# Second-layer attention: query and key projections as three F32R products, with SBUF buffers shared to make room

A Trainium2 kernel in raw Bass, reviewed for correctness before it was run.

## The reference

~~~python
import numpy as np
import jax
import jax.numpy as jnp
def _softmax(x, axis=-1):
    return jax.nn.softmax(x, axis=axis)
def _gelu(x):
    return jax.nn.gelu(x, approximate=True)
def _silu(x):
    return jax.nn.silu(x)
def _sigmoid(x):
    return jax.nn.sigmoid(x)
def _layernorm(x, axis=-1, eps=1e-05):
    m = jnp.mean(x, axis=axis, keepdims=True)
    v = jnp.var(x, axis=axis, keepdims=True)
    return (x - m) / jnp.sqrt(v + eps)
def _scatter_add(tgt, idx, src, axis=0):
    return tgt.at[idx].add(src)
def _segment_sum(src, seg, n):
    return jax.ops.segment_sum(src, seg, n)
kernel_name = 'mk_seq_postln_d2_jaxref_r8_33cdae'
def setup_inputs(seed: int=0):
    np.random.seed(seed)
    _w = jnp.asarray
    def _L0_attn_setup():
        import jax, jax.numpy as jnp
        import numpy as np
        N_HEADS = 16
        D_MODEL = 128
        key = jax.random.key(seed)
        kx, kw = jax.random.split(key)
        x = jax.random.normal(kx, (2, 256, 128), dtype=jnp.float32)
        W_qkv = jax.random.normal(kw, (128, 3 * 128), dtype=jnp.float32) * 0.02
        return {'x': x, 'W_qkv': W_qkv}
    _L0_attn_in = _L0_attn_setup()
    def _L0_ffn_setup():
        import jax, jax.numpy as jnp
        import numpy as np
        H = 128
        I = 64
        E = 32
        TOP_K = 6
        N_GROUP = 8
        TOPK_GROUP = 4
        SCALE = 2.5
        N_SHARED = 2
        SI = I * N_SHARED
        B, S = (2, 128)
        key = jax.random.key(seed)
        ks = jax.random.split(key, 8)
        x = jax.random.normal(ks[0], (B, S, H), jnp.float32)
        gate_weight = jax.random.normal(ks[1], (E, H), jnp.float32) * 0.02
        e_score_correction_bias = jax.random.normal(ks[2], (E,), jnp.float32) * 0.01
        experts_gate_up = jax.random.normal(ks[3], (E, 2 * I, H), jnp.float32) * 0.02
        experts_down = jax.random.normal(ks[4], (E, H, I), jnp.float32) * 0.02
        shared_gate_w = jax.random.normal(ks[5], (SI, H), jnp.float32) * 0.02
        shared_up_w = jax.random.normal(ks[6], (SI, H), jnp.float32) * 0.02
        shared_down_w = jax.random.normal(ks[7], (H, SI), jnp.float32) * 0.02
        return {'x': x, 'gate_weight': gate_weight, 'e_score_correction_bias': e_score_correction_bias, 'experts_gate_up': experts_gate_up, 'experts_down': experts_down, 'shared_gate_w': shared_gate_w, 'shared_up_w': shared_up_w, 'shared_down_w': shared_down_w}
    _L0_ffn_in = _L0_ffn_setup()
    def _L1_attn_setup():
        import jax, jax.numpy as jnp
        import numpy as np
        D = 128
        H = 16
        HD = D // H
        ROPE_BASE = 10000.0
        EPS_RMS = 1e-08
        EPS_RENORM = 1e-08
        def rms_norm(x, scale):
            norm = jnp.mean(x * x, axis=-1, keepdims=True)
            return scale * (x * jax.lax.rsqrt(norm + EPS_RMS))
        def rope_tables(seq_len):
            inv_freq = 1.0 / ROPE_BASE ** (jnp.arange(0, HD, 2, dtype=jnp.float32) / HD)
            t = jnp.arange(seq_len, dtype=jnp.float32)
            freqs = t[:, None] * inv_freq[None, :]
            emb = jnp.concatenate([freqs, freqs], axis=-1)
            return (jnp.cos(emb), jnp.sin(emb))
        def apply_rotary(x, cos, sin):
            x1 = x[..., ::2]
            x2 = x[..., 1::2]
            x_rot = jnp.stack([-x2, x1], axis=-1).reshape(x.shape)
            return x * cos + x_rot * sin
        key = jax.random.key(seed)
        ks = jax.random.split(key, 11)
        B, L = (2, 256)
        s = 1.0 / np.sqrt(D)
        inp = {'x': jax.random.normal(ks[0], (B, L, D), dtype=jnp.float32), 'q_w': jax.random.uniform(ks[1], (D, D), jnp.float32, -s, s), 'q_b': jax.random.uniform(ks[2], (D,), jnp.float32, -s, s), 'k_w': jax.random.uniform(ks[3], (D, D), jnp.float32, -s, s), 'k_b': jax.random.uniform(ks[4], (D,), jnp.float32, -s, s), 'v_w': jax.random.uniform(ks[5], (D, D), jnp.float32, -s, s), 'v_b': jax.random.uniform(ks[6], (D,), jnp.float32, -s, s), 'o_w': jax.random.uniform(ks[7], (D, D), jnp.float32, -s, s), 'o_b': jax.random.uniform(ks[8], (D,), jnp.float32, -s, s), 'qn_scale': jnp.ones((D,), dtype=jnp.float32), 'kn_scale': jnp.ones((D,), dtype=jnp.float32)}
        return inp
    _L1_attn_in = _L1_attn_setup()
    def _L1_ffn_setup():
        import jax, jax.numpy as jnp
        import numpy as np
        DIM = 128
        HIDDEN = 384
        SCALE = 1.0 / 127.0
        def _dequant(w_int, dtype):
            return w_int.astype(dtype) * jnp.asarray(SCALE, dtype)
        key = jax.random.key(seed)
        k_x, k_g, k_u, k_d = jax.random.split(key, 4)
        x = jax.random.normal(k_x, (4, 256, DIM), dtype=jnp.float32)
        w_gate = jax.random.randint(k_g, (HIDDEN, DIM), -127, 128, dtype=jnp.int32)
        w_up = jax.random.randint(k_u, (HIDDEN, DIM), -127, 128, dtype=jnp.int32)
        w_down = jax.random.randint(k_d, (DIM, HIDDEN), -127, 128, dtype=jnp.int32)
        return {'x': x, 'w_gate': w_gate, 'w_up': w_up, 'w_down': w_down}
    _L1_ffn_in = _L1_ffn_setup()
    _d = {'L0_attn_x': _L0_attn_in['x'], 'L0_attn_W_qkv': _L0_attn_in['W_qkv'], 'L0_ffn_gate_weight': _L0_ffn_in['gate_weight'], 'L0_ffn_e_score_correction_bias': _L0_ffn_in['e_score_correction_bias'], 'L0_ffn_experts_gate_up': _L0_ffn_in['experts_gate_up'], 'L0_ffn_experts_down': _L0_ffn_in['experts_down'], 'L0_ffn_shared_gate_w': _L0_ffn_in['shared_gate_w'], 'L0_ffn_shared_up_w': _L0_ffn_in['shared_up_w'], 'L0_ffn_shared_down_w': _L0_ffn_in['shared_down_w'], 'L1_attn_q_w': _L1_attn_in['q_w'], 'L1_attn_q_b': _L1_attn_in['q_b'], 'L1_attn_k_w': _L1_attn_in['k_w'], 'L1_attn_k_b': _L1_attn_in['k_b'], 'L1_attn_v_w': _L1_attn_in['v_w'], 'L1_attn_v_b': _L1_attn_in['v_b'], 'L1_attn_o_w': _L1_attn_in['o_w'], 'L1_attn_o_b': _L1_attn_in['o_b'], 'L1_attn_qn_scale': _L1_attn_in['qn_scale'], 'L1_attn_kn_scale': _L1_attn_in['kn_scale'], 'L1_ffn_w_gate': _L1_ffn_in['w_gate'], 'L1_ffn_w_up': _L1_ffn_in['w_up'], 'L1_ffn_w_down': _L1_ffn_in['w_down']}
    _x0 = _d['L0_attn_x']
    _d['L0_attn_x'] = jax.random.normal(jax.random.fold_in(jax.random.key(seed), 1), (8, 512, 128), dtype=_x0.dtype)
    del _x0
    return _d
def reference(L0_attn_x, L0_attn_W_qkv, L0_ffn_gate_weight, L0_ffn_e_score_correction_bias, L0_ffn_experts_gate_up, L0_ffn_experts_down, L0_ffn_shared_gate_w, L0_ffn_shared_up_w, L0_ffn_shared_down_w, L1_attn_q_w, L1_attn_q_b, L1_attn_k_w, L1_attn_k_b, L1_attn_v_w, L1_attn_v_b, L1_attn_o_w, L1_attn_o_b, L1_attn_qn_scale, L1_attn_kn_scale, L1_ffn_w_gate, L1_ffn_w_up, L1_ffn_w_down):
    def _L0_attn_ref(x, W_qkv):
        import jax, jax.numpy as jnp
        import numpy as np
        N_HEADS = 16
        D_MODEL = 128
        B, N, C = x.shape
        hd = D_MODEL // N_HEADS
        qkv = x @ W_qkv
        q, k, v = jnp.split(qkv, 3, axis=-1)
        def heads(t):
            return t.reshape(B, N, N_HEADS, hd).transpose(0, 2, 1, 3)
        q, k, v = (heads(q), heads(k), heads(v))
        scores = jnp.einsum('bhnd,bhmd->bhnm', q, k) / jnp.sqrt(jnp.float32(D_MODEL))
        attn = jax.nn.softmax(scores, axis=-1)
        out = jnp.einsum('bhnm,bhmd->bhnd', attn, v)
        out = out.transpose(0, 2, 1, 3).reshape(B, N, D_MODEL)
        return out
    def _L0_ffn_ref(x, gate_weight, e_score_correction_bias, experts_gate_up, experts_down, shared_gate_w, shared_up_w, shared_down_w):
        import jax, jax.numpy as jnp
        import numpy as np
        H = 128
        I = 64
        E = 32
        TOP_K = 6
        N_GROUP = 8
        TOPK_GROUP = 4
        SCALE = 2.5
        N_SHARED = 2
        SI = I * N_SHARED
        B, S = (2, 128)
        b, s, h = x.shape
        xf = x.reshape(-1, h)
        T = xf.shape[0]
        logits = xf.astype(jnp.float32) @ gate_weight.astype(jnp.float32).T
        scores = jax.nn.sigmoid(logits)
        sfc = scores + e_score_correction_bias[None, :]
        gs = E // N_GROUP
        group_scores = sfc.reshape(T, N_GROUP, gs).max(axis=-1)
        _, gidx = jax.lax.top_k(group_scores, TOPK_GROUP)
        gmask = jnp.zeros((T, N_GROUP), bool).at[jnp.arange(T)[:, None], gidx].set(True)
        smask = jnp.repeat(gmask, gs, axis=1)
        masked = jnp.where(smask, sfc, 0.0)
        _, topk_idx = jax.lax.top_k(masked, TOP_K)
        tw = jnp.take_along_axis(scores, topk_idx, axis=1)
        tw = tw / (tw.sum(-1, keepdims=True) + 1e-20)
        tw = (tw * SCALE).astype(xf.dtype)
        combine = jnp.zeros((T, E), xf.dtype).at[jnp.arange(T)[:, None], topk_idx].add(tw)
        def expert_step(acc, inp):
            gu, dn, c = inp
            g = xf @ gu[:I].T
            u = xf @ gu[I:].T
            o = jax.nn.silu(g) * u @ dn.T
            return (acc + c[:, None] * o, None)
        routed, _ = jax.lax.scan(expert_step, jnp.zeros_like(xf), (experts_gate_up, experts_down, combine.T))
        sh = jax.nn.silu(xf @ shared_gate_w.T) * (xf @ shared_up_w.T)
        shared_out = sh @ shared_down_w.T
        return (routed + shared_out).reshape(b, s, h)
    def _L1_attn_ref(x, q_w, q_b, k_w, k_b, v_w, v_b, o_w, o_b, qn_scale, kn_scale):
        import jax, jax.numpy as jnp
        import numpy as np
        D = 128
        H = 16
        HD = D // H
        ROPE_BASE = 10000.0
        EPS_RMS = 1e-08
        EPS_RENORM = 1e-08
        def rms_norm(x, scale):
            norm = jnp.mean(x * x, axis=-1, keepdims=True)
            return scale * (x * jax.lax.rsqrt(norm + EPS_RMS))
        def rope_tables(seq_len):
            inv_freq = 1.0 / ROPE_BASE ** (jnp.arange(0, HD, 2, dtype=jnp.float32) / HD)
            t = jnp.arange(seq_len, dtype=jnp.float32)
            freqs = t[:, None] * inv_freq[None, :]
            emb = jnp.concatenate([freqs, freqs], axis=-1)
            return (jnp.cos(emb), jnp.sin(emb))
        def apply_rotary(x, cos, sin):
            x1 = x[..., ::2]
            x2 = x[..., 1::2]
            x_rot = jnp.stack([-x2, x1], axis=-1).reshape(x.shape)
            return x * cos + x_rot * sin
        B, L, _ = x.shape
        q = rms_norm(x, qn_scale) @ q_w.T + q_b
        k = rms_norm(x, kn_scale) @ k_w.T + k_b
        v = x @ v_w.T + v_b
        q = q.reshape(B, L, H, HD).transpose(0, 2, 1, 3)
        k = k.reshape(B, L, H, HD).transpose(0, 2, 1, 3)
        v = v.reshape(B, L, H, HD).transpose(0, 2, 1, 3)
        cos, sin = rope_tables(L)
        q = apply_rotary(q, cos, sin)
        k = apply_rotary(k, cos, sin)
        scale = 1.0 / np.sqrt(HD)
        scores = jnp.einsum('bhqd,bhkd->bhqk', q, k) * scale
        weights = jax.nn.sigmoid(scores)
        weights = weights / (jnp.sum(weights, axis=-1, keepdims=True) + EPS_RENORM)
        attn = jnp.einsum('bhqk,bhkd->bhqd', weights, v)
        attn = attn.transpose(0, 2, 1, 3).reshape(B, L, D)
        return attn @ o_w.T + o_b
    def _L1_ffn_ref(x, w_gate, w_up, w_down):
        import jax, jax.numpy as jnp
        import numpy as np
        DIM = 128
        HIDDEN = 384
        SCALE = 1.0 / 127.0
        def _dequant(w_int, dtype):
            return w_int.astype(dtype) * jnp.asarray(SCALE, dtype)
        wg = _dequant(w_gate, x.dtype)
        wu = _dequant(w_up, x.dtype)
        wd = _dequant(w_down, x.dtype)
        gate = jnp.einsum('bsd,hd->bsh', x, wg)
        up = jnp.einsum('bsd,hd->bsh', x, wu)
        h = jax.nn.silu(gate) * up
        return jnp.einsum('bsh,dh->bsd', h, wd)
    x = L0_attn_x
    x = _layernorm(x + _L0_attn_ref(x, L0_attn_W_qkv), axis=-1)
    x = _layernorm(x + _L0_ffn_ref(x, L0_ffn_gate_weight, L0_ffn_e_score_correction_bias, L0_ffn_experts_gate_up, L0_ffn_experts_down, L0_ffn_shared_gate_w, L0_ffn_shared_up_w, L0_ffn_shared_down_w), axis=-1)
    x = _layernorm(x + _L1_attn_ref(x, L1_attn_q_w, L1_attn_q_b, L1_attn_k_w, L1_attn_k_b, L1_attn_v_w, L1_attn_v_b, L1_attn_o_w, L1_attn_o_b, L1_attn_qn_scale, L1_attn_kn_scale), axis=-1)
    x = _layernorm(x + _L1_ffn_ref(x, L1_ffn_w_gate, L1_ffn_w_up, L1_ffn_w_down), axis=-1)
    return x
_drawn_inputs = setup_inputs
def setup_inputs(seed=0):
    import zlib
    import numpy as np
    out = dict(_drawn_inputs(seed))
    spreads = {'L1_attn_qn_scale': (1.0, 0.6), 'L1_attn_kn_scale': (1.0, 0.6)}
    factors = {'L0_attn_W_qkv': 3.77,
     'L0_ffn_gate_weight': 8.0,
     'L0_ffn_e_score_correction_bias': 8.0,
     'L0_ffn_experts_gate_up': 8.0,
     'L0_ffn_experts_down': 8.0,
     'L0_ffn_shared_gate_w': 6.864,
     'L0_ffn_shared_up_w': 6.813,
     'L0_ffn_shared_down_w': 6.762,
     'L1_attn_q_w': 8.0,
     'L1_attn_q_b': 200.0,
     'L1_attn_k_w': 8.0,
     'L1_attn_k_b': 200.0}
    for name, (base, spread) in spreads.items():
        noise = np.random.default_rng([zlib.crc32(name.encode()), seed]).standard_normal(out[name].shape)
        drawn = base * np.exp(spread * noise) if base else spread * noise
        out[name] = jnp.asarray(drawn.astype(out[name].dtype))
    for name, factor in factors.items():
        out[name] = (out[name] * factor).astype(out[name].dtype)
    return out
~~~

## The kernel before

This version passed the check below.

Parts that the change does not touch are left out, as marked.

~~~python
from contextlib import ExitStack
import concourse.bass as bass
from concourse import mybir
F32 = mybir.dt.float32
F32R = mybir.dt.float32r
BF16 = mybir.dt.bfloat16
U32 = mybir.dt.uint32
I32 = mybir.dt.int32
ALU = mybir.AluOpType
ACT = mybir.ActivationFunctionType
AX = mybir.AxisListType
P = 128
NB = 8
T = 512
NT = T // P
H = 16
HD = P // H
HG = 4
NG = H // HG
CT = P // HG
PARTS = 3
QKR = PARTS * PARTS * HD
QKP = 96
MXR = QKP + PARTS
UN = 2
NU = NG * NT * (HG // UN)
PSLOTS = 4
NE = NG * NT
E = 32
EI = 64
NPAIR = E // 2
FF = NPAIR + 1
TOPG, TOPK, NGRP = 4, 6, 8
ROUTE_SCALE = 2.5
HID = 384
NH3 = HID // P
LN_EPS = 1e-5
RMS_EPS = 1e-8
RENORM_EPS = 1e-8
WEIGHT_SCALE = 1.0 / 127.0
S1_N = H * NT
FB = 3
LATE = 22
V_AT, Q_AT, K_AT = 12, 26, 34
MT_AT = (56, 25)
OT_AT = (29, 46, 62, 11)
SUM_AT, STATS_AT, NORM_AT = 14, 18, 23
LOOP_U = 12
LOOP_U1 = 16
V1_AT, RMS_AT, SCALE_AT = 2, 16, 18
FRONT_AT = (17, 19, 21, 23, 25, 27)
TURN_AT, ALL_AT, PROJECT_AT, NORM1_AT, X_AT = 4, 6, 8, 11, 14
HH = H // 2
ATT1_SHAPES = {"w": [P, 6, P], "bqk": [P, 4], "norm_scale": [P, 2], "vb": [P, P], "ob": [P, P], "cos": [P, T],
               "sin": [P, T]}
GUEST_AT = {"v": V_AT, "q": Q_AT, "k": K_AT, "max0": MT_AT[0], "max1": MT_AT[1],
            "o0": OT_AT[0], "o1": OT_AT[1], "o2": OT_AT[2], "o3": OT_AT[3]}
TURNS = [t for n in range(S1_N) for t in [g for g, at in GUEST_AT.items() if at == n] + [n]]
BANK = {t: i % FB for i, t in enumerate(TURNS)}
# ... lines 60 to 83 left out
def layernorm_buffers(ctx, nc, name):
    def sb(n, shape):
        return ctx.enter_context(nc.sbuf_tensor(f"{name}_{n}", shape, F32))
    def sem(n):
        return ctx.enter_context(nc.semaphore(f"{name}_{n}"))
# ... lines 89 to 101 left out
def layernorm_apply(nc, dve, g, ln, b, y):
    X = g["X"]
# ... lines 104 to 108 left out
def layernorm_pool(nc, pool, g, ln, b):
# ... lines 110 to 112 left out
    nc.gpsimd.tensor_tensor(ln["rstd"][:, :], ln["ve"][:, :], g["neg_half"][:, :], ALU.pow).then_inc(ln["pool"], 1)
def split_in_parts(eng, ops, src, rest, parts, k, split, parts_done, zero=None):
    def copy(dst, a):
        if zero is None:
# ... lines 117 to 119 left out
    eng.wait_ge(split, 3 * k + 1)
    ops.tensor_tensor(rest, src, parts[:, 0, :], ALU.subtract).then_inc(split, 1)
    eng.wait_ge(split, 3 * k + 2)
    copy(parts[:, 1, :], rest).then_inc(split, 1)
    eng.wait_ge(split, 3 * k + 3)
    ops.tensor_tensor(parts[:, 2, :], rest, parts[:, 1, :], ALU.subtract).then_inc(parts_done, 1)
def walk(eng, units, loop_u=LOOP_U, qk_first=False):
    if qk_first:
        units(-2, 0, 0, NU, True, False, False, False)
# ... lines 129 to 137 left out
def attention0(nc, g, x_t, w_qkv, load_more, more_in):
    X, ident = g["X"], g["ident"]
    scratch = [[nc.dram_tensor(f"parts_{n}{i}", [5, P, T], BF16).ap() for i in range(2)] for n in "qk"]
    with ExitStack() as ctx:
        def sb(name, shape, dt=F32):
            return ctx.enter_context(nc.sbuf_tensor("a0_" + name, shape, dt))
        def sem(name):
            return ctx.enter_context(nc.semaphore("a0_" + name))
# ... lines 146 to 161 left out
        ps_s = ctx.enter_context(nc.psum_tensor("a0_ps_s", [P, 2, UN, T], F32))
        ps_f = ctx.enter_context(nc.psum_tensor("a0_ps_f", [P, FB, T], F32))
        ps_o = ctx.enter_context(nc.psum_tensor("a0_ps_o", [P, T], F32))
# ... lines 165 to 177 left out
        PARTS_C, OUT_C, MAX_C = 2, 3 * 16, PARTS * 16
        block = ctx.enter_context(nc.Block())
        @block.sync
        def _(sp):
            def load_xt(b, p):
                sp.dma_start(xt[p][:, :], x_t[:, bass.ds(b * T, T)]).then_inc(xt_in[p], 16)
            def parts_to_dram(b, p):
                for n, seg in ((0, 0), (1, 0), (1, 1)):
# ... lines 186 to 190 left out
                    else:
                        sp.dma_start(dst[:, PARTS:5, :], parts[:, n, 0:2, :]).then_inc(parts_out, 16)
            def stack(b, p, grp, before=False):
                if before:
                    sp.wait_ge(s2_done, NU * (b - 2) + (grp + 1) * (NU // NG) + S2_C)
# ... lines 196 to 245 left out
        def _(act):
            def take(dst, src, ready, value, done):
                act.wait_ge(ready, value)
                nc.scalar.activation(dst, src, ACT.Copy).then_inc(done, 1)
            def take_v(b, p):
                take(va[p][:, :, :, 0:HD],
# ... lines 252 to 284 left out
        def _(pe):
# ... lines 286 to 375 left out
            def turn_o(b, grp):
                pe.wait_ge(o_taken, NG * b + grp + 1 + O_C)
                for qt in range(NT):
                    mm = nc.tensor.transpose(ps_f[:, BANK[f"o{grp}"], qt * P:(qt + 1) * P],
                                             osb[:, grp % 2, qt * P:(qt + 1) * P], ident[:, :])
                mm.then_inc(ot_done, 1)
# ... lines 382 to 406 left out
        def _(dve):
# ... lines 408 to 412 left out
            def reduce_max(b, n, bank):
                dve.wait_ge(s1_done, S1_N * b + n + 1)
                nc.vector.tensor_reduce(nmax[:, n // NT, n % NT:n % NT + 1], ps_f[:, bank, :], AX.X, ALU.max,
                                        negate=True).then_inc(max_done, 1)
            def split_max(b, half_no):
                k = 2 * b + half_no
                src = ps_f[0:HH * NT, BANK[f"max{half_no}"], 0:P]
                dve.wait_ge(max_in, MAX_C * k + MAX_C)
                dve.wait_ge(mt_done, k + 1)
                nc.vector.tensor_copy(mparts[:, 0, :], src).then_inc(mt_chain, 1)
                dve.wait_ge(mt_chain, 2 * k + 1)
                nc.vector.tensor_tensor(mrest[:, :], src, mparts[:, 0, :], ALU.subtract).then_inc(mt_split, 1)
                dve.wait_ge(mt_split, k + 1)
                nc.vector.tensor_copy(mparts[:, 1, :], mrest[:, :]).then_inc(mt_chain, 1)
                dve.wait_ge(mt_chain, 2 * k + 2)
                nc.vector.tensor_tensor(mparts[:, 2, :], mrest[:, :], mparts[:, 1, :],
                                        ALU.subtract).then_inc(mt_parts, 1)
            def divide(b, grp):
                o = ps_f[:, BANK[f"o{grp}"], :].rearrange("p (k j c) -> p k j c", k=NT, c=CT)
                dve.wait_ge(ot_done, NG * b + grp + 1 + OT_C)
                dve.wait_ge(att_done, NG * b + grp + ATT_C)
# ... lines 434 to 436 left out
                nc.vector.tensor_tensor(dst, o[:, :, :, 0:HD],
                                        rec[:, :, :].unsqueeze(3).broadcast_to([P, NT, HG, HD]),
                                        ALU.mult).then_inc(att_done, 1)
            def add_x(b):
                dve.wait_ge(att_done, NG * (b + 1) + ATT_C)
# ... lines 442 to 490 left out
            walk(pool, units)
            layernorm_pool(nc, pool, g, ln, NB - 1)
def attention1(nc, g, c, xh, xl, ff):
    X, ident = g["X"], g["ident"]
    scratch = [[nc.dram_tensor(f"parts1_{n}{i}", [5, P, T], BF16).ap() for i in range(2)] for n in "qk"]
    with ExitStack() as ctx:
        def sb(name, shape, dt=F32):
            return ctx.enter_context(nc.sbuf_tensor("a1_" + name, shape, dt))
        def sem(name):
            return ctx.enter_context(nc.semaphore("a1_" + name))
        w, bqk, norm_scale, vb, ob, cos, sin = (c[n] for n in ATT1_SHAPES)
        xb = sb("xb", [P, NT, P])
        xn = sb("xn", [P, NT, P])
        xr = sb("xr", [P, NT, P])
        ms = sb("ms", [P, NT])
        rr = sb("rr", [P, NT])
        xrt = sb("xrt", [P, T])
        turned = sb("turned", [P, 2, T])
        att_t = sb("att_t", [P, T])
        xt = [sb(f"xt{i}", [P, T]) for i in range(2)]
        qk = sb("qk", [P, 2, T])
        rest = sb("rest", [P, T])
        parts = sb("parts", [P, 2, PARTS, T], BF16)
        qs = [sb(f"qs{i}", [P, H, T], BF16) for i in range(2)]
        ks = [sb(f"ks{i}", [P, H, T], BF16) for i in range(2)]
        va = [sb(f"va{i}", [P, NT, H, CT]) for i in range(2)]
        prob = sb("prob", [P, PSLOTS, UN, T])
        osb = sb("osb", [P, 2, T])
        rec = sb("rec", [P, NT, HG])
        att = sb("att", [P, NT, P])
        ln = layernorm_buffers(ctx, nc, "a1")
        ps_s = ctx.enter_context(nc.psum_tensor("a1_ps_s", [P, 2, UN, T], F32))
        ps_f = ctx.enter_context(nc.psum_tensor("a1_ps_f", [P, 2, T], F32))
        ps_o = ctx.enter_context(nc.psum_tensor("a1_ps_o", [P, T], F32))
        ps_t = ctx.enter_context(nc.psum_tensor("a1_ps_t", [P, NT, P], F32))
        fill_in, w_scaled, cleared = sem("fill_in"), sem("w_scaled"), sem("cleared")
        x_step, x_pow, xr_done = sem("x_step"), sem("x_pow"), sem("xr_done")
        f_done, f_taken, rope_step, rope_done = sem("f_done"), sem("f_taken"), sem("rope_step"), sem("rope_done")
        v_done, v_taken, split, parts_done = sem("v_done"), sem("v_taken"), sem("split"), sem("parts_done")
        parts_out, stack_in = sem("parts_out"), [[sem(f"stack_in{i}{j}") for j in range(NG)] for i in range(2)]
        at_done, at_taken, y_done, y_taken = sem("at_done"), sem("at_taken"), sem("y_done"), sem("y_taken")
        xn_done, x_turned, x_hi, x_parted = sem("xn_done"), sem("x_turned"), sem("x_hi"), sem("x_parted")
        s2_done, exp_done, pv_done = sem("s2_done"), sem("exp_done"), sem("pv_done")
        o_taken, ot_done, rec_done, att_done, sum_done = (
            sem(n) for n in ("o_taken", "ot_done", "rec_done", "att_done", "sum_done"))
        S2_C, EXP_C, PV_C, O_C, OT_C, ATT_C = NU, 2, PSLOTS // 2, 1, 2, 1
        PARTS_C, OUT_C = 2, 3 * 16
        FN = 6
        Y_C, R_C, XP_C = 1, 1, 1
        block = ctx.enter_context(nc.Block())
        @block.sync
        def _(sp):
# ... lines 543 to 570 left out
            stack(0, 0)
            for src, ints, _, _ in ff["weights"]:
                sp.dma_start(ints[:, :, :], src).then_inc(ff["in"], 16)
            parts_to_dram(1, 1)
            with sp.Fori(0, (NB - 2) // 2) as i:
                step(2 * i, 0, True, True)
                step(2 * i + 1, 1, True, True)
            step(NB - 2, 0, False, True)
        @block.scalar
        def _(act):
            def take(dst, src, ready, value, done):
                act.wait_ge(ready, value)
                nc.scalar.activation(dst, src, ACT.Copy).then_inc(done, 1)
            def take_o(b, grp):
                act.wait_ge(ot_done, NG * b + grp - 1 + OT_C)
# ... lines 586 to 593 left out
                                             scale=float(HD) ** -0.5).then_inc(exp_done, 1)
                    if u % 8 == 1 and (back if u > 8 else tail):
                        take_o(*((b, u // 8 - 1) if u > 8 else (b - 1, NG - 1)))
            act.sem_inc(exp_done, EXP_C)
            act.sem_inc(o_taken, O_C)
            walk(act, units, LOOP_U1, True)
            take_o(NB - 1, NG - 1)
        @block.tensor
        def _(pe):
            pe.sem_inc(s2_done, S2_C)
            pe.sem_inc(pv_done, PV_C)
            pe.sem_inc(ot_done, OT_C)
            pe.wait_ge(w_scaled, 2)
            def v_product(b, p):
                pe.wait_ge(f_taken, FN * (b + 1))
                for kt in range(NT):
                    mm = nc.tensor.matmul(ps_f[:, 1, kt * P:(kt + 1) * P], xt[p][:, kt * P:(kt + 1) * P],
                                          w[:, 4, :], start=True, stop=True)
                mm.then_inc(v_done, 1)
            def front_use(b, p, k, v_too):
                if k == 0:
                    pe.wait_ge(x_step, 4 * b + 1)
                elif k == 1:
                    pe.wait_ge(xr_done, b + 1)
                    if v_too:
                        pe.wait_ge(v_taken, b)
                if k >= 2:
                    pe.wait_ge(f_taken, FN * b + max(k - 1, 2))
                if k < 2:
                    src = (xb, xr)[k]
                    for kt in range(NT):
                        mm = nc.tensor.transpose(ps_f[:, k, kt * P:(kt + 1) * P], src[:, kt, :], g["ident"][:, :])
                else:
                    mm = nc.tensor.matmul(ps_f[:, k % 2, :], w[:, k - 2, :], xrt[:, :], start=True, stop=True)
                mm.then_inc(f_done, 1)
            def s2(b, p, u):
                grp, kt, pair = u // (2 * NT), u // 2 % NT, u % 2
                if u % (2 * NT) == 0:
                    pe.wait_ge(stack_in[p][grp], 16 * (b - p) + 32)
                pe.wait_ge(exp_done, NU * b + u - 1 + EXP_C)
                for i in range(UN):
                    h = grp * HG + pair * UN + i
                    mm = nc.tensor.matmul(ps_s[:, u % 2, i, :], ks[p][0:QKP, h, kt * P:(kt + 1) * P],
                                          qs[p][0:QKP, h, :], start=True, stop=True)
                mm.then_inc(s2_done, 1)
            def pv(b, p, e):
# ... lines 640 to 672 left out
            def turn_x_next(b, held):
                pe.wait_ge(xn_done, b + 1)
                pe.wait_ge(att_done, held)
                for kt in range(NT):
                    mm = nc.tensor.transpose(ps_t[:, kt, :], xn[:, kt, :], ident[:, :])
                mm.then_inc(x_turned, 1)
            def units(b, p, u0, u1, qk_on, front, back, tail):
# ... lines 680 to 702 left out
            project(NB - 1)
            pe.wait_ge(y_taken, NB + Y_C)
            turn_x_next(NB - 1, NG * NB + ATT_C)
        @block.vector
        def _(dve):
            dve.sem_inc(y_taken, Y_C)
            dve.sem_inc(x_parted, XP_C)
            dve.sem_inc(rope_done, R_C)
            dve.sem_inc(att_done, ATT_C)
            for n in range(2):
                nc.vector.tensor_scalar(w[:, 2 * n:2 * n + 2, :], w[:, 2 * n:2 * n + 2, :], norm_scale[:, n:n + 1],
                                        None, ALU.mult).then_inc(w_scaled, 1)
            def rms(b):
                c = 4 * b
                nc.vector.tensor_copy(xb[:, :, :], X[:, b, :, :]).then_inc(x_step, 1)
                dve.wait_ge(x_step, c + 1)
                nc.vector.tensor_tensor(xr[:, :, :], xb[:, :, :], xb[:, :, :], ALU.mult).then_inc(x_step, 1)
                dve.wait_ge(x_step, c + 2)
                nc.vector.tensor_reduce(ms[:, :], xr[:, :, :], AX.X, ALU.add).then_inc(x_step, 1)
                dve.wait_ge(x_step, c + 3)
                nc.vector.tensor_scalar(ms[:, :], ms[:, :], 1.0 / P, RMS_EPS, ALU.mult, ALU.add).then_inc(x_step, 1)
            def scale_x(b):
                dve.wait_ge(x_pow, b + 1)
                nc.vector.tensor_tensor(xr[:, :, :], xb[:, :, :],
                                        rr[:, :].unsqueeze(2).broadcast_to([P, NT, P]), ALU.mult).then_inc(xr_done, 1)
            def take_front(b, p, k):
                dve.wait_ge(f_done, FN * b + k + 1)
                if k < 2:
                    nc.vector.tensor_copy((xt[p], xrt)[k][:, :], ps_f[:, k, :]).then_inc(f_taken, 1)
                    return
                n = (k - 2) // 2
                if k % 2 == 0:
                    dve.wait_ge(parts_done, 2 * b + n - 1 + PARTS_C)
                    dve.wait_ge(rope_done, 2 * b + n + R_C)
                nc.vector.scalar_tensor_tensor(turned[:, k % 2, :], ps_f[:, k % 2, :], bqk[:, k - 2:k - 1],
                                               (cos, sin)[k % 2][:, :], ALU.add, ALU.mult).then_inc(f_taken, 1)
                if k % 2:
                    dve.wait_ge(f_taken, FN * b + k + 1)
                    nc.vector.tensor_tensor(qk[:, n, :], turned[:, 0, :], turned[:, 1, :],
                                            ALU.add).then_inc(rope_done, 1)
            def take_v(b, p):
# ... lines 744 to 746 left out
                nc.vector.tensor_tensor(va[p][:, :, :, 0:HD],
                                        ps_f[:, 1, :].rearrange("p (k h d) -> p k h d", k=NT, h=H),
                                        vb[:, :].rearrange("p (h d) -> p h d", h=H).unsqueeze(1).broadcast_to(
                                            [P, NT, H, HD]), ALU.add).then_inc(v_taken, 1)
            def divide(b, grp):
# ... lines 752 to 758 left out
                nc.vector.tensor_tensor(dst, o[:, :, :, 0:HD],
                                        rec[:, :, :].unsqueeze(3).broadcast_to([P, NT, HG, HD]),
                                        ALU.mult).then_inc(att_done, 1)
            def take_all(b):
                dve.wait_ge(at_done, b + 1)
# ... lines 764 to 775 left out
            def norm(b):
                layernorm_apply(nc, dve, g, ln, b, att)
                dve.wait_ge(ln["x_done"], b + 1)
                nc.vector.memset(ln["gate"][:, :], 0.0)
                nc.vector.tensor_copy(xn[:, :, :], X[:, b, :, :]).then_inc(xn_done, 1)
            def part_x(b):
                src = ps_t[:, :, :].rearrange("p k d -> p (k d)")
                dve.wait_ge(x_turned, b + 1)
                nc.vector.memset(ln["gate"][:, :], 0.0)
                nc.vector.tensor_copy(xh[:, b, :], src).then_inc(x_hi, 1)
                dve.wait_ge(x_hi, b + 1)
                nc.vector.tensor_tensor(xl[:, b, :], src, xh[:, b, :], ALU.subtract).then_inc(x_parted, 1)
            def units(b, p, u0, u1, qk_on, front, back, tail):
                if isinstance(b, int) and b == 0 and u0 == 0:
                    prepare_ffn_weights(nc, dve, ff)
                for u in range(u0, u1):
                    if front and u == V1_AT:
                        take_v(b + 1, 1 - p)
                    if u % 8 == TURN_AT and (back if u > 8 else tail):
                        divide(*((b, u // 8 - 1) if u > 8 else (b - 1, NG - 1)))
                    if u == ALL_AT and tail:
                        take_all(b - 1)
                    if u == PROJECT_AT and tail:
                        add_x(b - 1)
                    if u == NORM1_AT and tail:
                        norm(b - 1)
                    if u == X_AT and tail:
# ... lines 803 to 843 left out
def shared(ctx, nc, x, ident_in, fill):
    def sb(name, shape):
        return ctx.enter_context(nc.sbuf_tensor("g_" + name, shape, F32))
    def sem(name):
        return ctx.enter_context(nc.semaphore(name))
    return {"X": sb("X", [P, NB, NT, P]), "ident": sb("ident", [P, P]), "eps": sb("eps", [P, NT]),
            "neg_half": sb("neg_half", [P, NT]), "zero": sb("zero", [P, 1]), "x": x, "fill": fill, "ident_in": ident_in,
            "x_in": sem("x_in"), "x_out": sem("x_out"), "consts_in": sem("consts_in"), "consts": sem("consts")}
def setup(nc, g):
    with nc.Block() as block:
# ... lines 854 to 862 left out
def turn_x_and_route(nc, g, r, ctx, xh, xl, weights, gate):
    X, exp_logits = g["X"], g["exp_logits"]
    xt = ctx.enter_context(nc.sbuf_tensor("moe_xt", [P, NB, T], F32))
    ps = ctx.enter_context(nc.psum_tensor("moe_ps_x", [P, 2, T], F32))
    ps_l0 = ctx.enter_context(nc.psum_tensor("moe_ps_l0", [P, T], F32))
    ps_l = ctx.enter_context(nc.psum_tensor("moe_ps_l", [P, 2 * T // E, E], F32))
    turned, copied, x_hi, w_hi, parted, logits, exp_done = (
        ctx.enter_context(nc.semaphore("moe_" + n))
        for n in ("turned", "copied", "x_hi", "w_hi", "parted", "logits", "exp_done"))
    W_POOL, X_POOL = (1, 2), range(5)
    with nc.Block() as block:
        @block.tensor
        def _(pe):
            for b in range(NB):
                if b >= 2:
                    pe.wait_ge(copied, b - 1)
                for k in range(NT):
                    mm = nc.tensor.transpose(ps[:, b % 2, k * P:(k + 1) * P], X[:, b, k, :], g["ident"][:, :])
                mm.then_inc(turned, 1)
            for b in range(NB):
                pe.wait_ge(copied, b + 1)
                for k in range(NT):
                    dst = ps_l0[:, k * E:(k + 1) * E] if b == 0 else ps_l[:, (b - 1) * NT + k, :]
                    mm = nc.tensor.matmul(dst, xt[:, b, k * P:(k + 1) * P], gate[:, :], start=True, stop=True)
                if b in (0, NB - 1):
                    mm.then_inc(logits, 1)
        @block.scalar
        def _(act):
            def weight_hi(n):
                nc.scalar.activation(weights[n][1][:, :, :], weights[n][0][:, :, :], ACT.Copy).then_inc(w_hi, 1)
            def x_part(b):
                act.wait_ge(copied, b + 1)
                nc.scalar.activation(xh[:, b, :], xt[:, b, :], ACT.Copy).then_inc(x_hi, 1)
            weight_hi(0)
            weight_hi(1)
# ... lines 898 to 908 left out
        def _(dve):
            nc.vector.tensor_copy(r["identb"][:, :], g["ident"][:, :])
            for b in range(NB):
                dve.wait_ge(turned, b + 1)
                nc.vector.tensor_copy(xt[:, b, :], ps[:, b % 2, :]).then_inc(copied, 1)
            for n, (raw, hi, lo) in enumerate(weights):
                if n not in W_POOL:
                    dve.wait_ge(w_hi, n + 1)
                    nc.vector.tensor_tensor(lo[:, :, :], raw[:, :, :], hi[:, :, :], ALU.subtract).then_inc(parted, 1)
            dve.wait_ge(exp_done, 1)
            for k in range(STEPS):
                route_step(nc, dve, g, r, 0, k)
            for b in range(NB):
                if b not in X_POOL:
                    dve.wait_ge(x_hi, b + 1)
                    nc.vector.tensor_tensor(xl[:, b, :], xt[:, b, :], xh[:, b, :], ALU.subtract).then_inc(parted, 1)
        @block.gpsimd
        def _(pool):
            for n in W_POOL:
                raw, hi, lo = weights[n]
                pool.wait_ge(w_hi, n + 1)
                nc.gpsimd.tensor_tensor(lo[:, :, :], raw[:, :, :], hi[:, :, :], ALU.subtract).then_inc(parted, 1)
            for b in X_POOL:
                pool.wait_ge(x_hi, b + 1)
                nc.gpsimd.tensor_tensor(xl[:, b, :], xt[:, b, :], xh[:, b, :], ALU.subtract).then_inc(parted, 1)
def router_buffers(ctx, nc, g):
    def sb(name, shape, dt=F32):
        return ctx.enter_context(nc.sbuf_tensor("r_" + name, shape, dt))
    r = {n: sb(n, shape) for n, shape in (
        ("e1", [P, NT, E]), ("score", [P, NT, E]), ("sfc", [P, NT, E]), ("gmax", [P, NT, NGRP]),
        ("top", [P, NT, 8]), ("topf", [P, NT, 8]), ("gmask", [P, NT, NGRP]), ("hit", [P, NT, TOPK, E]),
# ... lines 940 to 943 left out
    r["vec"] = ctx.enter_context(nc.semaphore("r_vec"))
    return r
STEPS = 25
STEPS_BEHIND = (4, 6, 8, 8, 8, 10, 10, 12, 13, 14, 15, 18, 22, STEPS)
def route_step(nc, dve, g, r, b, k):
# ... lines 949 to 959 left out
    def hits(n, width):
        shape = [P, NT, n, width]
        return v.tensor_tensor(r["hit"][:, :, 0:n, 0:width], r["topf"][:, :, 0:n].unsqueeze(3).broadcast_to(shape),
                               g["iota"][:, 0:width].unsqueeze(1).unsqueeze(1).broadcast_to(shape), ALU.is_equal)
# ... lines 964 to 1018 left out
def feed_forward(nc, g, name, n_un, xh, xl, wg, wu, wd, routed=None, out=None):
    with ExitStack() as ctx:
        def sb(n, shape, dt=F32):
            return ctx.enter_context(nc.sbuf_tensor(f"{name}_{n}", shape, dt))
        def sem(n):
            return ctx.enter_context(nc.semaphore(f"{name}_{n}"))
        X = g["X"]
        LAG = 3
        END = n_un + LAG
        CT_TURN, CT_COPY = 15, 16
        RG = 2 if routed else 3
        RH = min(4, n_un)
# ... lines 1031 to 1039 left out
        ps = ctx.enter_context(nc.psum_tensor(f"{name}_ps", [P, 8, T], F32))
# ... lines 1041 to 1050 left out
        C = 6
# ... lines 1052 to 1066 left out
        def end_of(b, j, delay=0):
            unit = at(b, j, END + delay)
            return unit[0] if unit is not None and unit[1] == 0 else None
        def walk(eng, step):
            peel = (END + 3) // n_un
# ... lines 1072 to 1081 left out
        block = ctx.enter_context(nc.Block())
        if out is not None:
            @block.sync
            def _(sp):
# ... lines 1086 to 1091 left out
        def _(pe):
            pe.sem_inc(d_done, C)
            def product(dst, w, x_parts, j):
                hi, lo = x_parts
                nc.tensor.matmul(dst, w[0][:, j, :], hi, start=True, stop=False)
                nc.tensor.matmul(dst, w[1][:, j, :], hi, start=False, stop=False)
                return nc.tensor.matmul(dst, w[0][:, j, :], lo, start=False, stop=True)
            def unit(b, j):
                n = n_un * b + j
# ... lines 1101 to 1111 left out
            def down(b, j):
# ... lines 1113 to 1116 left out
                k = part_at(j)
                nc.tensor.matmul(ps_d, wd[0][:, j, :], hh[:, k, :], start=(j == 0), stop=False)
                nc.tensor.matmul(ps_d, wd[1][:, j, :], hh[:, k, :], start=False, stop=False)
                pe.wait_ge(hl_done, n + 1 + C)
                nc.tensor.matmul(ps_d, wd[0][:, j, :], hl[:, k, :], start=False,
                                 stop=(j == n_un - 1)).then_inc(d_done, 1)
            def turn(b):
# ... lines 1124 to 1137 left out
            def step(b, j):
                if at(b, j) is not None:
                    unit(b, j)
                if at(b, j, LAG) is not None:
                    down(*at(b, j, LAG))
                if end_of(b, j) is not None:
                    turn(end_of(b, j))
                if j == CT_TURN and routes(b):
# ... lines 1146 to 1150 left out
        def _(act):
# ... lines 1152 to 1164 left out
            def step(b, j):
                if end_of(b, j) is not None:
                    act.wait_ge(d_done, n_un * (end_of(b, j) + 1) + C)
                    nc.scalar.activation(dsb[:, :], ps_d, ACT.Copy).then_inc(d_taken, 1)
                if at(b, j) is not None:
                    silu(b, j)
                if at(b, j, 1) is not None:
                    hidden_hi(*at(b, j, 1))
            walk(act, step)
        @block.vector
        def _(dve):
# ... lines 1176 to 1179 left out
            def unit(b, j):
# ... lines 1181 to 1184 left out
                if j < n_c:
                    nc.vector.tensor_tensor(prod[:, bank(j), :], *src, ALU.mult).then_inc(prod_done, 1)
                    dve.wait_ge(prod_done, n + 1 + C)
                    dve.wait_ge(c_done, n_c * b + j + 1)
                    dve.wait_ge(hl_done, n - since(j, hid_at) + 1 + C)
                    nc.vector.tensor_tensor(dst, prod[:, bank(j), :], ps_c[:, j % 2, :],
                                            ALU.mult).then_inc(hid_done, 1)
                else:
                    dve.wait_ge(hl_done, n - since(j, hid_at) + 1 + C)
                    nc.vector.tensor_tensor(dst, *src, ALU.mult).then_inc(prod_done, 1)
                    dve.wait_ge(prod_done, n + 1 + C)
                    nc.vector.memset(ln["gate"][:, :], 0.0).then_inc(hid_done, 1)
# ... lines 1197 to 1200 left out
            def step(b, j):
                if at(b, j) is not None:
                    unit(b, j)
                if end_of(b, j, 3) is not None:
                    layernorm_apply(nc, dve, g, ln, end_of(b, j, 3), y)
                if end_of(b, j) is not None:
                    e = end_of(b, j)
                    dve.wait_ge(ln["x_done"], e + 1)
                    dve.wait_ge(t_done, e + 1)
                    nc.vector.tensor_tensor(y[:, :, :], ps_t.rearrange("p (k d) -> p k d", k=NT), X[:, e, :, :],
                                            ALU.add).then_inc(t_taken, 1)
                if end_of(b, j, 1) is not None:
                    dve.wait_ge(t_taken, end_of(b, j, 1) + 1 + C)
                    layernorm_stats(nc, dve, ln, end_of(b, j, 1), y)
# ... lines 1215 to 1224 left out
        def _(pool):
            pool.sem_inc(hl_done, C)
            def hidden_lo(b, j):
                n = n_un * b + j
                pool.wait_ge(hh_done, n + 1 + C)
                nc.gpsimd.tensor_tensor(hl[:, part_at(j), :], hid[:, hid_at(j), :], hh[:, part_at(j), :],
                                        ALU.subtract).then_inc(hl_done, 1)
            def step(b, j):
                if at(b, j, 1) is not None:
                    hidden_lo(*at(b, j, 1))
                if end_of(b, j, 2) is not None:
                    layernorm_pool(nc, pool, g, ln, end_of(b, j, 2))
            walk(pool, step)
def prepare_ffn_weights(nc, dve, ff):
    done, w, n = ff["done"], ff["w"], 0
    dve.wait_ge(ff["in"], 16 * len(ff["weights"]))
    for _, ints, hi, lo in ff["weights"]:
        nc.vector.tensor_copy(w[:, :, :], ints[:, :, :]).then_inc(done, 1)
        dve.wait_ge(done, n + 1)
        nc.vector.tensor_scalar(w[:, :, :], w[:, :, :], WEIGHT_SCALE, None, ALU.mult).then_inc(done, 1)
        dve.wait_ge(done, n + 2)
        nc.vector.tensor_copy(hi[:, :, :], w[:, :, :]).then_inc(done, 1)
        dve.wait_ge(done, n + 3)
        nc.vector.tensor_tensor(lo[:, :, :], w[:, :, :], hi[:, :, :], ALU.subtract).then_inc(done, 1)
        n += 4
        dve.wait_ge(done, n)
def program(nc, ident, fill, iota, sel, x, x_t, w_qkv, gate_t, bias, wg, wu, wd, w1, b1, v_b, o_b, qn, kn, cos, sin,
            fg, fu, fd, out):
    with ExitStack() as ctx:
        g = shared(ctx, nc, x, ident, fill)
        c1 = {n: ctx.enter_context(nc.sbuf_tensor("a1_" + n, shape, F32)) for n, shape in ATT1_SHAPES.items()}
        c1_in = ctx.enter_context(nc.semaphore("a1_in"))
        setup(nc, g)
        with ExitStack() as part:
            def sb(name, shape, dt=F32, ctx=part):
                return ctx.enter_context(nc.sbuf_tensor(name, shape, dt))
# ... lines 1261 to 1264 left out
            moe_in = part.enter_context(nc.semaphore("moe_in"))
# ... lines 1266 to 1288 left out
            xh, xl = sb("moe_xh", [P, NB, T], F32R), sb("moe_xl", [P, NB, T], F32R)
            g["exp_logits"] = sb("moe_exp", [P, NB * NT, E])
            r = router_buffers(part, nc, g)
            with ExitStack() as turning:
                turn_x_and_route(nc, g, r, turning, xh, xl, weights, gate_sb)
            feed_forward(nc, g, "moe", FF, xh, xl, *(w[1:] for w in weights),
                         routed=(r, sel_sb))
        with ExitStack() as part:
            def sb(name, shape, dt=F32):
                return part.enter_context(nc.sbuf_tensor(name, shape, dt))
            shape = [P, NH3, P]
            ff = {"in": part.enter_context(nc.semaphore("ff_in")), "done": part.enter_context(nc.semaphore("ff_done")),
                  "w": sb("ff_w", shape),
                  "weights": [(src, sb("ff_i" + n, shape, I32), sb("ff_whi" + n, shape, F32R),
                               sb("ff_wlo" + n, shape, F32R)) for n, src in (("g", fg), ("u", fu), ("d", fd))]}
            xh, xl = sb("ff_xh", [P, NB, T], F32R), sb("ff_xl", [P, NB, T], F32R)
            attention1(nc, g, c1, xh, xl, ff)
            feed_forward(nc, g, "ff", NH3, xh, xl, *(w[2:] for w in ff["weights"]), out=out)
def layouts(i):
    import numpy as np
    r = {}
    r["ident"] = np.eye(P, dtype=np.float32)
    r["fill"] = np.stack([np.zeros(H * T), np.ones(H * T)]).astype("bfloat16")
    r["iota"] = np.arange(E, dtype=np.float32)
    sel = np.zeros((PARTS, E, NPAIR, P), np.float32)
# ... lines 1314 to 1321 left out
    order = heads * HD + dims
    turned = heads * HD + (dims ^ 1)
    w = np.asarray(i["L0_attn_W_qkv"])
    r["w_qkv"] = np.ascontiguousarray(np.concatenate([w[:, :P][:, order], w[:, P:2 * P][:, order], w[:, 2 * P:]], 1))
# ... lines 1326 to 1335 left out
    q, k, v, o = (np.asarray(i[f"L1_attn_{n}_w"]).T for n in "qkvo")
    r["w1"] = np.ascontiguousarray(np.stack([q[:, order], q[:, turned], k[:, order], k[:, turned], v, o], 1))
    qb, kb = np.asarray(i["L1_attn_q_b"]), np.asarray(i["L1_attn_k_b"])
    r["b1"] = np.ascontiguousarray(np.stack([qb[order], qb[turned], kb[order], kb[turned]], 1))
    r["v_b"], r["o_b"] = np.asarray(i["L1_attn_v_b"]), np.asarray(i["L1_attn_o_b"])
    r["qn"] = np.asarray(i["L1_attn_qn_scale"]).reshape(P, 1)
    r["kn"] = np.asarray(i["L1_attn_kn_scale"]).reshape(P, 1)
    inv = (1.0 / np.float32(10000.0) ** (np.arange(0, HD, 2, dtype=np.float32) / np.float32(HD))).astype(np.float32)
    freq = inv[dims % (HD // 2)][:, None] * np.arange(T, dtype=np.float32)[None, :]
    r["cos"] = np.cos(freq).astype(np.float32)
    r["sin"] = (np.sin(freq) * np.where(dims % 2, 1, -1)[:, None]).astype(np.float32)
    for n, a in (("fg", "gate"), ("fu", "up")):
        r[n] = np.ascontiguousarray(np.asarray(i["L1_ffn_w_" + a]).T.reshape(P, NH3, P))
    r["fd"] = np.ascontiguousarray(np.asarray(i["L1_ffn_w_down"]).T.reshape(NH3, P, P).transpose(1, 0, 2))
    return r
def kernel(**inputs):
    import concourse.bacc as _bacc
    from concourse import mybir as _mybir
    from concourse.bass_utils import run_bass_kernel_spmd as _run
    nc = _bacc.Bacc("TRN2", target_bir_lowering=False, num_devices=1)
    arrays, args = {}, []
    for name, a in layouts(inputs).items():
        arrays[f"in_{name}"] = a
        args.append(nc.dram_tensor(f"in_{name}", a.shape, _mybir.dt.from_np(a.dtype), kind="ExternalInput").ap())
    out = nc.dram_tensor("out_x", (NB, T, P), F32, kind="ExternalOutput").ap()
# ... lines 1361 to 1364 left out
~~~

## The change

The query and key projections of the second attention stop using a plain fp32 matmul. The scaled weights and the turned, normalised activations are each split into a rounded F32R part and an F32R remainder, and three matmuls accumulate hi·hi, lo·hi and hi·lo in one PSUM bank. To pay for the four new buffers, `xn` becomes another name for `xb`, `ff_w` is dropped, and `prepare_ffn_weights` uses part of `turned` as its workspace.

~~~diff
--- before.py
+++ after.py
@@ -499,13 +499,14 @@
         def sem(name):
             return ctx.enter_context(nc.semaphore("a1_" + name))
         w, bqk, norm_scale, vb, ob, cos, sin = (c[n] for n in ATT1_SHAPES)
         xb = sb("xb", [P, NT, P])
-        xn = sb("xn", [P, NT, P])
+        xn = xb
         xr = sb("xr", [P, NT, P])
         ms = sb("ms", [P, NT])
         rr = sb("rr", [P, NT])
-        xrt = sb("xrt", [P, T])
+        xrh, xrl = sb("xrh", [P, T], F32R), sb("xrl", [P, T], F32R)
+        wh, wl = sb("wh", [P, 4, P], F32R), sb("wl", [P, 4, P], F32R)
         turned = sb("turned", [P, 2, T])
         att_t = sb("att_t", [P, T])
         xt = [sb(f"xt{i}", [P, T]) for i in range(2)]
         qk = sb("qk", [P, 2, T])
@@ -524,8 +525,9 @@
         ps_o = ctx.enter_context(nc.psum_tensor("a1_ps_o", [P, T], F32))
         ps_t = ctx.enter_context(nc.psum_tensor("a1_ps_t", [P, NT, P], F32))
         fill_in, w_scaled, cleared = sem("fill_in"), sem("w_scaled"), sem("cleared")
         x_step, x_pow, xr_done = sem("x_step"), sem("x_pow"), sem("xr_done")
+        xrh_done = sem("xrh_done")
         f_done, f_taken, rope_step, rope_done = sem("f_done"), sem("f_taken"), sem("rope_step"), sem("rope_done")
         v_done, v_taken, split, parts_done = sem("v_done"), sem("v_taken"), sem("split"), sem("parts_done")
         parts_out, stack_in = sem("parts_out"), [[sem(f"stack_in{i}{j}") for j in range(NG)] for i in range(2)]
         at_done, at_taken, y_done, y_taken = sem("at_done"), sem("at_taken"), sem("y_done"), sem("y_taken")
@@ -602,9 +604,9 @@
         def _(pe):
             pe.sem_inc(s2_done, S2_C)
             pe.sem_inc(pv_done, PV_C)
             pe.sem_inc(ot_done, OT_C)
-            pe.wait_ge(w_scaled, 2)
+            pe.wait_ge(w_scaled, 4)
             def v_product(b, p):
                 pe.wait_ge(f_taken, FN * (b + 1))
                 for kt in range(NT):
                     mm = nc.tensor.matmul(ps_f[:, 1, kt * P:(kt + 1) * P], xt[p][:, kt * P:(kt + 1) * P],
@@ -623,9 +625,12 @@
                     src = (xb, xr)[k]
                     for kt in range(NT):
                         mm = nc.tensor.transpose(ps_f[:, k, kt * P:(kt + 1) * P], src[:, kt, :], g["ident"][:, :])
                 else:
-                    mm = nc.tensor.matmul(ps_f[:, k % 2, :], w[:, k - 2, :], xrt[:, :], start=True, stop=True)
+                    dst = ps_f[:, k % 2, :]
+                    nc.tensor.matmul(dst, wh[:, k - 2, :], xrh[:, :], start=True, stop=False)
+                    nc.tensor.matmul(dst, wl[:, k - 2, :], xrh[:, :], start=False, stop=False)
+                    mm = nc.tensor.matmul(dst, wh[:, k - 2, :], xrl[:, :], start=False, stop=True)
                 mm.then_inc(f_done, 1)
             def s2(b, p, u):
                 grp, kt, pair = u // (2 * NT), u // 2 % NT, u % 2
                 if u % (2 * NT) == 0:
@@ -711,8 +716,12 @@
             dve.sem_inc(att_done, ATT_C)
             for n in range(2):
                 nc.vector.tensor_scalar(w[:, 2 * n:2 * n + 2, :], w[:, 2 * n:2 * n + 2, :], norm_scale[:, n:n + 1],
                                         None, ALU.mult).then_inc(w_scaled, 1)
+            dve.wait_ge(w_scaled, 2)
+            nc.vector.tensor_copy(wh[:, :, :], w[:, 0:4, :]).then_inc(w_scaled, 1)
+            dve.wait_ge(w_scaled, 3)
+            nc.vector.tensor_tensor(wl[:, :, :], w[:, 0:4, :], wh[:, :, :], ALU.subtract).then_inc(w_scaled, 1)
             def rms(b):
                 c = 4 * b
                 nc.vector.tensor_copy(xb[:, :, :], X[:, b, :, :]).then_inc(x_step, 1)
                 dve.wait_ge(x_step, c + 1)
@@ -726,10 +735,15 @@
                 nc.vector.tensor_tensor(xr[:, :, :], xb[:, :, :],
                                         rr[:, :].unsqueeze(2).broadcast_to([P, NT, P]), ALU.mult).then_inc(xr_done, 1)
             def take_front(b, p, k):
                 dve.wait_ge(f_done, FN * b + k + 1)
-                if k < 2:
-                    nc.vector.tensor_copy((xt[p], xrt)[k][:, :], ps_f[:, k, :]).then_inc(f_taken, 1)
+                if k == 0:
+                    nc.vector.tensor_copy(xt[p][:, :], ps_f[:, k, :]).then_inc(f_taken, 1)
+                    return
+                if k == 1:
+                    nc.vector.tensor_copy(xrh[:, :], ps_f[:, k, :]).then_inc(xrh_done, 1)
+                    dve.wait_ge(xrh_done, b + 1)
+                    nc.vector.tensor_tensor(xrl[:, :], ps_f[:, k, :], xrh[:, :], ALU.subtract).then_inc(f_taken, 1)
                     return
                 n = (k - 2) // 2
                 if k % 2 == 0:
                     dve.wait_ge(parts_done, 2 * b + n - 1 + PARTS_C)
@@ -786,9 +800,9 @@
                 dve.wait_ge(x_hi, b + 1)
                 nc.vector.tensor_tensor(xl[:, b, :], src, xh[:, b, :], ALU.subtract).then_inc(x_parted, 1)
             def units(b, p, u0, u1, qk_on, front, back, tail):
                 if isinstance(b, int) and b == 0 and u0 == 0:
-                    prepare_ffn_weights(nc, dve, ff)
+                    prepare_ffn_weights(nc, dve, ff, turned[:, 0, 0:HID].rearrange("p (n d) -> p n d", n=NH3))
                 for u in range(u0, u1):
                     if front and u == V1_AT:
                         take_v(b + 1, 1 - p)
                     if u % 8 == TURN_AT and (back if u > 8 else tail):
@@ -1234,19 +1248,19 @@
                     hidden_lo(*at(b, j, 1))
                 if end_of(b, j, 2) is not None:
                     layernorm_pool(nc, pool, g, ln, end_of(b, j, 2))
             walk(pool, step)
-def prepare_ffn_weights(nc, dve, ff):
-    done, w, n = ff["done"], ff["w"], 0
+def prepare_ffn_weights(nc, dve, ff, w):
+    done, n = ff["done"], 0
     dve.wait_ge(ff["in"], 16 * len(ff["weights"]))
     for _, ints, hi, lo in ff["weights"]:
-        nc.vector.tensor_copy(w[:, :, :], ints[:, :, :]).then_inc(done, 1)
+        nc.vector.tensor_copy(w, ints[:, :, :]).then_inc(done, 1)
         dve.wait_ge(done, n + 1)
-        nc.vector.tensor_scalar(w[:, :, :], w[:, :, :], WEIGHT_SCALE, None, ALU.mult).then_inc(done, 1)
+        nc.vector.tensor_scalar(w, w, WEIGHT_SCALE, None, ALU.mult).then_inc(done, 1)
         dve.wait_ge(done, n + 2)
-        nc.vector.tensor_copy(hi[:, :, :], w[:, :, :]).then_inc(done, 1)
+        nc.vector.tensor_copy(hi[:, :, :], w).then_inc(done, 1)
         dve.wait_ge(done, n + 3)
-        nc.vector.tensor_tensor(lo[:, :, :], w[:, :, :], hi[:, :, :], ALU.subtract).then_inc(done, 1)
+        nc.vector.tensor_tensor(lo[:, :, :], w, hi[:, :, :], ALU.subtract).then_inc(done, 1)
         n += 4
         dve.wait_ge(done, n)
 def program(nc, ident, fill, iota, sel, x, x_t, w_qkv, gate_t, bias, wg, wu, wd, w1, b1, v_b, o_b, qn, kn, cos, sin,
             fg, fu, fd, out):
@@ -1297,9 +1311,8 @@
             def sb(name, shape, dt=F32):
                 return part.enter_context(nc.sbuf_tensor(name, shape, dt))
             shape = [P, NH3, P]
             ff = {"in": part.enter_context(nc.semaphore("ff_in")), "done": part.enter_context(nc.semaphore("ff_done")),
-                  "w": sb("ff_w", shape),
                   "weights": [(src, sb("ff_i" + n, shape, I32), sb("ff_whi" + n, shape, F32R),
                                sb("ff_wlo" + n, shape, F32R)) for n, src in (("g", fg), ("u", fu), ("d", fd))]}
             xh, xl = sb("ff_xh", [P, NB, T], F32R), sb("ff_xl", [P, NB, T], F32R)
             attention1(nc, g, c1, xh, xl, ff)
~~~

## The check

The check is the build for the chip, then a run in the instruction-level simulator with its race detector on. The run must end, and the outputs must be finite and agree with the reference within bounds. The ways it can end:

A. it passes
B. a data race: two accesses to the same memory (SBUF, PSUM or DRAM) that nothing orders, a PSUM bank conflict among them
C. a semaphore race: a wait that different increments can meet, or an increment or clear that is not ordered with a wait and can change what the wait sees
D. deadlock or hang: instructions wait on each other for ever, whether the build finds the cycle, the simulator stops, or the run times out
E. NaN or inf turns up in an output or on the way
F. wrong values: finite, but they differ from the reference by more than the check allows
G. a read of memory that was never written or still holds another tile's data, or an access out of bounds
H. the build refuses the kernel: no space, an operand or instruction that the hardware rules do not allow, or a check of the builder such as low-precision accumulation
I. the chip stops the program with an error

## The review, before the run

Part of the walk and of the DVE unit body is not shown. Where the schedule matters it is inferred from the visible waits and the SP program.

**Weight split.** `w_scaled` counts 1, 2 (scaling), 3 (`wh`) and 4 (`wl`). DVE waits for 2 and then 3, and PE waits for 4. Safe.

**`xrh`/`xrl`.** DVE copies to `xrh`, waits `xrh_done >= b + 1`, then writes `xrl` and only then increments `f_taken`. PE for k=2 waits `FN * b + 2`, so both parts are complete. The next block's overwrite waits `f_done` for its own k=1, which follows the last matmul of the previous block on PE. Safe.

**PSUM.** The three matmuls use start, middle and stop on one bank, and only the last increments `f_done`, so six per block still holds. Bank reuse is covered by `FN * b + max(k - 1, 2)`. Safe.

**`xn = xb`.**
- `norm` (u=11) writes it, and PE turns it after `xn_done`.
- `part_x` (u=14) waits `x_turned`, and `rms` rewrites it at u=16.
- PE's k=0 read and `scale_x` are both closed by the `f_done` waits for k=0 and k=1, before the next `norm`.

Safe.

**Space.** Added: 4 × 2048 B. Removed: 2048 + 2048 + 1536 B. The net is +2560 B per partition. The visible tensors sum to about 211,100 B, against the roughly 208 KiB (212,992 B) that the Trainium skill's SBUF page calls usable. It fits if the hidden layernorm buffers are small statistics.

**Numerics and dtypes.** The F32R copy, subtract and three-product pattern is the one both feed-forward layers already use. The dropped lo·lo term is negligible here.

**`turned` as workspace.** This place deserves the least trust. The view is 384 of 512 columns, correctly shaped. At its end `dve.wait_ge(done, n)` reaches 12, so the later `take_front` is safe. The entry is the problem.

- `walk(..., qk_first=True)` starts with `units(-2, ...)`. SP issues `parts_to_dram(1, 1)` before its loop. `v_product` and the `v_taken` wait agree that trip b handles q/k of block b+2.
- So when `units(0, ...)` calls `prepare_ffn_weights`, DVE has just issued block 1's k rotation: `tensor_tensor(qk[:, n, :], turned[:, 0, :], turned[:, 1, :], ALU.add).then_inc(rope_done, 1)`. That brings `rope_done` to 4 + `R_C` = 5.
- The next DVE write is `nc.vector.tensor_copy(w, ints[:, :, :])` into `turned[:, 0, 0:384]`. Its only wait is `ff["in"] >= 48`.
- SP issues those weight DMAs after `stack(0, 0)` but before `parts_to_dram(1, 1)`. Reaching 48 therefore implies at most that block 0's rotation finished (`rope_done` 3). No wait requires 5.
- Earlier waits in block 1's `take_front` reach only `rope_done` 4 and the two rotary multiplies through `f_taken`. They close the write-after-write, not the last read.

Both accesses are on DVE, so the question is whether queue order suffices. The kernel's own habits say it does not:
- `take_front` waits `rope_done, 2 * b + n + R_C` before it rewrites `turned`.
- The first attention's `divide` waits on its own `att_done`.
- `prepare_ffn_weights` waits `done` after the `lo` subtraction before reusing `w`.

Each of these guards a DVE write after a DVE read. The old private `ff_w` needed no such wait on entry; the shared buffer needs `rope_done >= 5`. A detector that models overlap within an engine reports this pair. If it accepts queue order for a read followed by a write, the version passes.

Chances: A 27%, B 57%, C 2%, D 2%, E 1%, F 3%, G 1%, H 6%, I 1%.

Forecast: B

## The result

The version failed with a data race.

~~~text
RaceCondition: Single-core race (core 0)
WRITE(a1_turned) without proper synchronization with prior op READ(a1_turned) which is DVE instruction #1554, but this WRITE is only synchronized with DVE instructions through #1553.
Prior Instruction I-8710 : DVE TensorTensor wait:S[a1_f_taken]>=12 out=[dt.float32@a1_qk_set+512:[[1024, 128], [1, 512]]] in=[dt.float32@a1_turned_set:[[1024, 128], [1, 512]], dt.float32@a1_turned_set+512:[[1024, 128], [1, 512]]] op=AluOpType.add  update:S[a1_rope_done]++1
Current Instruction I-8712 : DVE TensorCopy wait:S[ff_in]>=48 out=[dt.float32@a1_turned_set:[[1024, 128], [1, 384]]] in=[dt.int32@ff_ig_set:[[384, 128], [1, 384]]]  update:S[ff_done]++1
~~~

## The repair

A later version passed the same check. Against the failing version:

~~~diff
--- before.py
+++ after.py
@@ -795,18 +795,19 @@
             def part_x(b):
                 src = ps_t[:, :, :].rearrange("p k d -> p (k d)")
                 dve.wait_ge(x_turned, b + 1)
                 nc.vector.memset(ln["gate"][:, :], 0.0)
                 nc.vector.tensor_copy(xh[:, b, :], src).then_inc(x_hi, 1)
                 dve.wait_ge(x_hi, b + 1)
                 nc.vector.tensor_tensor(xl[:, b, :], src, xh[:, b, :], ALU.subtract).then_inc(x_parted, 1)
             def units(b, p, u0, u1, qk_on, front, back, tail):
                 if isinstance(b, int) and b == 0 and u0 == 0:
+                    dve.wait_ge(rope_done, 4 + R_C)
                     prepare_ffn_weights(nc, dve, ff, turned[:, 0, 0:HID].rearrange("p (n d) -> p n d", n=NH3))
                 for u in range(u0, u1):
                     if front and u == V1_AT:
                         take_v(b + 1, 1 - p)
                     if u % 8 == TURN_AT and (back if u > 8 else tail):
                         divide(*((b, u // 8 - 1) if u > 8 else (b - 1, NG - 1)))
                     if u == ALL_AT and tail:
                         take_all(b - 1)
                     if u == PROJECT_AT and tail:
~~~

## Why

**The fault.** The change gives `prepare_ffn_weights` part of `turned` as its workspace: `turned[:, 0, 0:HID].rearrange("p (n d) -> p n d", n=NH3)`. The old `ff_w` was used for nothing else in the code shown, so its first write had no earlier reader to wait for. `turned` has one, and the call still enters with only `dve.wait_ge(ff["in"], 16 * len(ff["weights"]))`.

**The prior instruction.** Instruction I-8710 is a DVE add that reads both halves of `a1_turned`, writes `a1_qk_set+512` and waits for `S[a1_f_taken]>=12`.
- In `take_front` that wait is `FN * b + k + 1`. With `FN` = 6, 12 means b = 1, k = 5.
- Then n = (5 − 2) // 2 = 1, which matches the output offset of 512 columns.
- It is therefore block 1's k rotation. Its increment is the fourth on `rope_done`, which starts at `R_C` = 1, so it brings the semaphore to 5.

**The current instruction.** I-8712 is the first copy in `prepare_ffn_weights`: `nc.vector.tensor_copy(w, ints[:, :, :])`. It writes columns 0 to 383 of the first half of `turned`, all of which I-8710 reads.

**What orders the two.** No wait does.
- The wait `S[ff_in]>=48` counts three weight DMAs. SP issues them after `stack(0, 0)` and before `parts_to_dram(1, 1)`, so they say nothing of block 1's rotation.
- The highest `rope_done` wait DVE has met is the one at k = 4 of block 1: 2·1 + 1 + 1 = 4.
- `f_taken >= 12` proves that the second rotary multiply finished. The tool's words "only synchronized with DVE instructions through #1553" fit this: the add itself, #1554, is the first instruction not covered. That #1553 is that multiply is inferred; the message does not print it.

Both accesses are on DVE. The detector does not accept queue order for this write after a read, so it reports the pair.

**The repair.** Its single added line is `dve.wait_ge(rope_done, 4 + R_C)`, placed before the call. It waits for 5. Only four increments plus the initial `R_C` can have happened by then, so 5 means that both rotations of block 0 and both of block 1 are complete. That includes I-8710's read.

The line cannot hang, because the four increments come from earlier DVE instructions. The guard `b == 0 and u0 == 0` keeps the constant right, since only two blocks have been rotated by then. It is a true completion wait on the last reader, so it cures the race rather than hiding it. Later writes of `turned` were already ordered by the closing `dve.wait_ge(done, n)`.

The F32R split, the `xn = xb` alias and the new `w_scaled` counts are unchanged by the repair, and the later version passed with them. They made the sharing of `turned` worthwhile, but they are not part of the race.

**Not settled.** The run stopped at the race, so nothing shows whether the failing version's outputs would have been right.

## On a chip

Whether it would do harm is not shown. The Trainium skill's VectorE page measures stale same-engine read-after-write without a semaphore and says a next instruction that is not held may start before the earlier one has drained, but it gives no measurement of a write after a read. If the copy did overtake the add's reads, block 1's rotated k would take in unscaled integer weights.

## The review in hindsight

The forecast and the place were both right. The deciding step was to count `rope_done` at the entry of `prepare_ffn_weights`: block 1's k rotation raises it to 5, while the last DVE wait reached 4 and `ff["in"] >= 48` implied nothing newer. The tool names the same pair, and the repair waits for the value that the review asked for, `rope_done >= 5`.

The review left open whether the detector accepts queue order on one engine, and put 27% on a pass. Its own evidence, that `take_front` waits for `rope_done` before it rewrites `turned` on the engine that read it, already pointed to the answer.

Its conclusion that the buffers fit and its clearance of the `xn` alias and the three matmuls stand, as the later version passed with them unchanged.

## What to carry to other kernels

When a private scratch buffer is replaced by part of a shared one, list the last readers and writers of the shared buffer, on each engine, before each entry and find the waits or explicit drains that prove that they have completed. Waits at the end of the borrowing protect only what comes afterwards. Do the count even where reader and writer are on the same engine: a wait on the reader's inputs proves that its producers finished, not that its reads did; for that, look for a wait on the reader's own increment or on something ordered after its completion, or for an explicit drain of that engine between the two.
